# A change to a kernel

A Trainium2 kernel in raw Bass. Each change is traced through the code before it is run; then its result is given, and at the end why.

## The inputs

From the reference program:

~~~python
kernel_name = 'mk_perceiver_d2_seqx_r8_306e96'
~~~

The reference program's inputs, by name, type and shape:

~~~text
x: float32 [64, 32, 256]
ctx_2048: float32 [64, 257, 256]
itok_BxS_0_1023: int32 [64, 32]
mask_Bx1xSxS_fk0: float32 [64, 1, 32, 32]
L0_xattn_Wq: float32 [256, 256]
L0_xattn_Wk: float32 [256, 256]
L0_xattn_Wv: float32 [256, 256]
L0_xattn_Wo: float32 [256, 256]
L0_xattn_gate: float32 [1, 32, 1, 1]
L0_attn_Wq: float32 [256, 256]
L0_attn_bq: float32 [256]
L0_attn_Wk: float32 [256, 256]
L0_attn_bk: float32 [256]
L0_attn_Wv: float32 [256, 256]
L0_attn_bv: float32 [256]
L0_attn_Wo: float32 [256, 256]
L0_attn_bo: float32 [256]
L0_ffn_w1: float32 [1024, 256]
L0_ffn_g1: float32 [256]
L0_ffn_w2: float32 [1024, 256]
L0_ffn_g2: float32 [256]
L0_ffn_w3: float32 [256, 1024]
L0_ffn_g3: float32 [1024]
L1_xattn_W_kvc: float32 [256, 64]
L1_xattn_W_dq: float32 [256, 96]
L1_xattn_W_uq: float32 [96, 2048]
L1_xattn_W_qr: float32 [96, 1024]
L1_xattn_W_uk: float32 [64, 2048]
L1_xattn_W_kr: float32 [64, 64]
L1_xattn_W_uv: float32 [64, 2048]
L1_xattn_W_o: float32 [2048, 256]
L1_attn_Wq: float32 [256, 256]
L1_attn_bq: float32 [256]
L1_attn_Wk: float32 [256, 256]
L1_attn_bk: float32 [256]
L1_attn_Wv: float32 [256, 256]
L1_attn_bv: float32 [256]
L1_attn_Wo: float32 [256, 256]
L1_attn_bo: float32 [256]
L1_attn_truth_gate: float32 [1]
L1_attn_balance_gate: float32 [1]
L1_attn_order_gate: float32 [1]
L1_attn_justice_gate: float32 [1]
L1_attn_harmony_gate: float32 [1]
L1_ffn_router_w: float32 [8, 256]
L1_ffn_gate_w: float32 [8, 512, 256]
L1_ffn_up_w: float32 [8, 512, 256]
L1_ffn_down_w: float32 [8, 256, 512]
~~~

## The kernel

This version passes the check below. Parts that the changes do not touch are left out, as marked.

~~~python
from collections import namedtuple
from contextlib import ExitStack
import numpy as np
import concourse.bass as bass
from concourse import mybir
F32 = mybir.dt.float32
BF16 = mybir.dt.bfloat16
I32 = mybir.dt.int32
F16 = mybir.dt.float16
ALU = mybir.AluOpType
ACT = mybir.ActivationFunctionType
AX = mybir.AxisListType
P = 128
HID = 256
KT = HID // P
B = 64
S = 32
NT = B * S // P
BT = P // S
# ... lines 20 to 23 left out
MAGIC = 12582912.0
FMIN = float(np.finfo(np.float32).min)
# ... lines 26 to 29 left out
NE, IE = 8, 512
KVC, QC, R = 64, 96, 64
NH1 = 16
# ... lines 33 to 38 stand in the diff
MARK = 1536.0
MAGIC_MARK = MAGIC + 0x4200
class Signal:
    def __init__(self, sem, per, base=0):
        self.sem, self.per, self.base = sem, per, base
    def at(self, turn, count):
        return turn * self.per + (count + self.base)
class Chain:
    def __init__(self, sem, per):
        self.sem, self.per = sem, per
        self.turn, self.n = 0, 0
    def at(self, turn):
        self.turn, self.n = turn, 0
    def link(self, eng, ins):
        self.n += 1
        ins.then_inc(self.sem, 1)
        eng.wait_ge(self.sem, self.turn * self.per + self.n)
    def end(self):
        assert self.n == self.per, (str(self.sem), self.n, self.per)
def spread(ap, axis, n):
    v = ap.unsqueeze(axis)
    shape = list(v.shape)
    shape[axis] = n
    return v.to_broadcast(shape)
def build(nc, d, out):
# ... lines 64 to 67 left out
    def shared(name, per, turns):
        sem, base = risen[name] if name in risen else (root.enter_context(nc.semaphore(name)), 0)
        risen[name] = (sem, base + per * turns)
        return Signal(sem, per, base)
    def chain(name, per):
        return Chain(root.enter_context(nc.semaphore(name)), per)
    def keep(name, shape, dt=F32):
        return root.enter_context(nc.sbuf_tensor(name, shape, dt))
    ps = root.enter_context(nc.psum_tensor("ps", [P, 8, 512], F32))
# ... lines 77 to 102 left out
    def norm_vector(dve, n):
# ... lines 104 to 109 left out
        dve.reciprocal(rstd_all[:, :], std_all[:, :]).then_inc(rstd_ready.sem, 1)
# ... lines 111 to 114 left out
    def normed(dve, dst, t):
        return dve.tensor_scalar(dst, x_all[:, t, :], mv_all[:, t, 0:1], rstd_all[:, bass.ds(t, 1)],
                                 ALU.subtract, ALU.mult)
    x_link = chain("x_link", 1)
# ... lines 119 to 122 left out
    class Shelf:
        def __init__(self, start):
            self.top = start
        def put(self, name, shape, dt=F32):
# ... lines 127 to 133 stand in the diff
    phases = []
    def phase(make):
        with ExitStack() as mem:
            def sb(name, shape, dt=F32):
                return mem.enter_context(nc.sbuf_tensor(name, shape, dt))
# ... lines 139 to 148 left out
    def adapter_attention(sb):
# ... lines 150 to 162 left out
        xn = sb("a_xn", [P, 2, HID])
        xnT = sb("a_xnT", [P, 2, KT, P])
# ... lines 165 to 193 left out
        xn_ready, xT_psum, xT_ready = shared("xn_ready", 1, NT), shared("xT_psum", 1, NT), shared("xT_ready", 1, NT)
        qk_psum, rope_done = shared("qk_psum", 1, NT), signal("a_rope_done")
# ... lines 196 to 203 left out
        score_psum, max_ready, self_out = shared("score_psum", 4, B), shared("max_ready", 4, B), signal("a_self_out", 4)
# ... lines 205 to 218 left out
        def rows(g):
            return slice(S * (g % HA), S * (g % HA) + S)
        def sp(eng):
# ... lines 222 to 230 left out
            for b in range(B):
# ... lines 232 to 234 left out
                for r in range(HA):
                    own_rows = v_self[at:at + S, b // BT, :].rearrange("p (m r e) -> p m r e", m=KT, r=HA)
                    eng.dma_start(vbd[j][rows(r), :, rows(r)], own_rows[:, :, r, :]).then_inc(vb_loaded[j].sem, 16)
# ... lines 238 to 243 left out
        def pool(eng):
# ... lines 245 to 248 left out
            def copies(b, j, first=False):
# ... lines 250 to 253 left out
                eng.tensor_tensor(qbd[j][:, :, :, :], spread(q_all[:, :, cols], 2, HA),
                                  spread(spread(hmask[:, :], 1, KT), 3, S), ALU.mult).then_inc(self_copied.sem, 1)
            def shares(b, j):
# ... lines 257 to 259 left out
                eng.tensor_tensor(ra[j][:, :, :, :], spread(spread(rr[j][:, 0, :], 2, HA), 3, D0),
                                  spread(spread(own[:, :], 1, G0), 3, D0), ALU.mult).then_inc(ra_ready.sem, 1)
                eng.wait_ge(ra_ready.sem, ra_ready.at(b, 1))
                eng.tensor_tensor(pra[j][:, :, :, :], ra[j][:, :, :, :],
                                  spread(spread(pr[j][:, :, 2 * P], 2, HA), 3, D0), ALU.mult).then_inc(pra_ready.sem, 1)
# ... lines 265 to 276 left out
        def scalar(act):
# ... lines 278 to 280 left out
            def input_out(t, j):
                act.wait_ge(xT_psum.sem, xT_psum.at(t, 1))
                act.activation(xnT[:, j, :, :], ps[:, 0, 0:HID].rearrange("p (k c) -> p k c", k=KT),
                               ACT.Copy).then_inc(xT_ready.sem, 1)
            def self_values(t, j):
                act.wait_ge(vs_psum.sem, vs_psum.at(t, 1))
                act.activation(v_self[:, t, :], ps[:, VS_BANK[j], 0:HID], ACT.Copy).then_inc(vs_ready.sem, 1)
# ... lines 288 to 369 left out
        def vector(dve):
# ... lines 371 to 382 left out
            def rotate(t, j):
# ... lines 384 to 388 left out
                half = D0 // 2
# ... lines 390 to 491 left out
        def tensor(pe):
# ... lines 493 to 500 left out
            def turn_x(t, j):
                pe.wait_ge(xn_ready.sem, xn_ready.at(t, 1))
                pe.wait_ge(xT_ready.sem, xT_ready.at(t, 0))
                for k in range(KT):
                    ins = pe.transpose(ps[:, 0, k * P:k * P + P], xn[:, j, k * P:k * P + P], ident[:, :])
                ins.then_inc(xT_psum.sem, 1)
# ... lines 507 to 686 left out
    def self_attention(sb):
        n = 1
        NH, DH = 4, 64
        wqk, wv, wo, bqk, bvT, bo, same = b_wqk, b_wv, b_wo, b_bqk, b_bvT, b_bo, b_same
        yb = sb("b_yb", [P, HID])
        xn = sb("b_xn", [P, HID])
        xnT = sb("b_xnT", [P, KT, P])
# ... lines 694 to 703 left out
        xn_ready, xT_psum, xT_ready = shared("xn_ready", 1, NT), shared("xT_psum", 1, NT), shared("xT_ready", 1, NT)
        qk_psum, qk_ready, v_psum, v_ready = (shared("qk_psum", 1, NT), shared("qk_ready", 4, NT), shared("both_self_sub_v_psum", 1, NT),
                                              shared("both_self_exp_v_ready", 1, NT))
        s_psum, sub_done, exp_done, p_ready = (shared("s_psum", 1, NT), shared("both_ratio_ready_sub_done_r2_done", 1, NT), shared("both_scaled_exp_done_z_half", 1, NT),
                                               shared("both_ra_ready_p_ready_z_ready", 1, NT))
        pT_psum, pT_ready, o_psum, o_ready, y_psum = (shared("pT_psum", 1, NT), shared("pT_ready", 1, NT), shared("o_psum", 1, NT),
                                                      shared("both_st_psum_o_ready_kn_out", 1, NT), shared("y_psum", 1, NT))
        link = chain("b_link", 4)
        def sp(eng):
            for j in range(3):
# ... lines 714 to 720 stand in the diff
            eng.wait_ge(yb_ready.sem, yb_ready.at(0, 1))
            for t in range(NT):
                eng.wait_ge(xn_ready.sem, xn_ready.at(t, 1))
                eng.tensor_tensor(x_all[:, t, :], x_all[:, t, :], yb[:, :], ALU.add).then_inc(xb_done.sem, 1)
        def scalar(act):
# ... lines 726 to 732 left out
            def queries_out(t):
                act.wait_ge(qk_psum.sem, qk_psum.at(t, 1))
                act.wait_ge(s_psum.sem, s_psum.at(t, 0))
# ... lines 736 to 738 left out
            def values_out(t):
# ... lines 740 to 742 left out
                act.activation(v[t % 2][:, :], ps[:, 2, 0:HID], ACT.Copy).then_inc(v_ready.sem, 1)
            def absolute(m, half):
                if half == 0:
                    act.wait_ge(c_w_loaded[m].sem, c_w_loaded[m].at(1, 0))
                if m or half:
                    act.wait_ge(c_abs_sum.sem, c_abs_sum.at(0, 2 * m + half))
                act.activation(c_abs[:, :], c_wf[m][:, half * FF:half * FF + FF], ACT.Abs,
                               accum_out=c_asum[:, 2 * m + half:2 * m + half + 1]).then_inc(c_abs_sum.sem, 1)
            def exps(t):
                act.wait_ge(sub_done.sem, sub_done.at(t, 1))
                act.activation(sc[:, :, :], sc[:, :, :], ACT.Exp).then_inc(exp_done.sem, 1)
            def step(t):
                act.wait_ge(pT_psum.sem, pT_psum.at(t, 1))
# ... lines 756 to 779 left out
        def vector(dve):
            dve.wait_ge(w_loaded.sem, w_loaded.at(1, 0))
            norm_vector(dve, n)
            def front(t):
                dve.wait_ge(xT_psum.sem, xT_psum.at(t, 0))
                normed(dve, xn[:, :], t).then_inc(xn_ready.sem, 1)
            def softmax(t, first=False):
                if not first:
                    dve.wait_ge(pT_psum.sem, pT_psum.at(t, 0))
                dve.wait_ge(s_psum.sem, s_psum.at(t, 1))
# ... lines 790 to 818 left out
            def ternary(m, half):
                cols = slice(half * FF, half * FF + FF)
                dve.wait_ge(c_scale_ready.sem, c_scale_ready.at(m, 3))
                if m or half:
                    dve.wait_ge(c_wt_ready.sem, c_wt_ready.at(0, 2 * m + half))
                dve.tensor_scalar(c_neg[:, :], c_wf[m][:, cols], c_ws[:, 6, m:m + 1], None, ALU.is_lt)\
                    .then_inc(c_neg_done.sem, 1)
                dve.wait_ge(c_neg_done.sem, c_neg_done.at(0, 2 * m + half + 1))
                dve.scalar_tensor_tensor(c_wt[:, m, cols], c_wf[m][:, cols], c_ws[:, 1, m:m + 1], c_neg[:, :], ALU.is_gt,
                                         ALU.subtract).then_inc(c_wt_ready.sem, 1)
# ... lines 829 to 843 left out
        def tensor(pe):
            pe.wait_ge(w_loaded.sem, w_loaded.at(1, 0))
            def turn(t):
                pe.wait_ge(xn_ready.sem, xn_ready.at(t, 1))
# ... lines 848 to 850 left out
            def queries(t):
# ... lines 852 to 858 left out
                ins.then_inc(qk_psum.sem, 1)
# ... lines 860 to 865 left out
            def scores(t):
# ... lines 867 to 872 left out
                ins.then_inc(s_psum.sem, 1)
            def turn_weights(t):
# ... lines 875 to 877 left out
                ins.then_inc(pT_psum.sem, 1)
# ... lines 879 to 957 left out
    def ternary_ffn(sb):
# ... lines 959 to 965 left out
        am = [sb(f"c_am{j}", [P, 2]) for j in range(2)]
# ... lines 967 to 985 left out
        link, tlink = chain("c_link", 3), chain("c_tlink", 4)
# ... lines 987 to 1079 left out
        def vector(dve):
# ... lines 1081 to 1100 left out
            def largest(t, j):
                link.at(t)
                dve.wait_ge(xg_ready.sem, xg_ready.at(t, 1))
                link.link(dve, dve.tensor_reduce(am[j][:, :], xg[:, :, :], AX.X, ALU.max, apply_absolute_value=True))
# ... lines 1105 to 1144 left out
            def rounded(t):
# ... lines 1146 to 1182 left out
        def tensor(pe):
# ... lines 1184 to 1220 left out
            def fold(i):
# ... lines 1222 to 1237 left out
                elif i >= 7:
                    for a in (2 * (i - 7), 2 * (i - 7) + 1):
                        for r in range(2):
                            half = slice(64 * r, 64 * r + 64)
# ... lines 1242 to 1276 left out
    def latent_attention(sb):
# ... lines 1278 to 1281 left out
        xn = sb("d_xn", [P, 2, HID])
        xnT = sb("d_xnT", [P, 2, KT, P])
# ... lines 1284 to 1303 left out
        xn_ready, xT_psum, xT_ready = shared("xn_ready", 1, NT), shared("xT_psum", 1, NT), shared("xT_ready", 1, NT)
# ... lines 1305 to 1310 left out
        score_psum, masked, max_ready, exp_done = (shared("score_psum", 2, B), signal("d_masked", 4),
                                                   shared("max_ready", 2, B), shared("exp_done", 2, B))
# ... lines 1313 to 1363 left out
        def steps(eng, step, written_out=False):
# ... lines 1365 to 1582 left out
        def tensor(pe):
            pe.wait_ge(w_loaded.sem, w_loaded.at(1, 0))
            pe.wait_ge(d_fold_out.sem, d_fold_out.at(1, 0))
            def turn_x(t, j):
                pe.wait_ge(xn_ready.sem, xn_ready.at(t, 1))
                pe.wait_ge(xT_ready.sem, xT_ready.at(t, 0))
                for k in range(KT):
                    ins = pe.transpose(ps[:, 0, k * P:k * P + P], xn[:, j, k * P:k * P + P], ident[:, :])
                ins.then_inc(xT_psum.sem, 1)
# ... lines 1592 to 1715 left out
    def gated_attention(sb):
        n = 4
        D = 16
        NH = NH1
# ... lines 1720 to 1737 left out
        xn = sb("e_xn", [P, HID])
        xnT = sb("e_xnT", [P, KT, P])
# ... lines 1740 to 1758 left out
        half = sb("e_half", [P, NH])
# ... lines 1760 to 1764 left out
        glink, link = chain("e_glink", 3), chain("e_link", 12)
        xn_ready, xT_psum, xT_ready = shared("xn_ready", 1, NT), shared("xT_psum", 1, NT), shared("xT_ready", 1, NT)
        qk_psum, qk_ready = shared("qk_psum", 1, NT), shared("qk_ready", 3 * KT, NT)
# ... lines 1768 to 1770 left out
        s_psum, kn_psum, sc_ready = shared("s_psum", 2, NT), shared("k_psum", 1, NT), shared("both_nhT_ready_sc_ready", 1, NT)
# ... lines 1772 to 1777 left out
        pT_psum, pT_ready, o_psum = shared("pT_psum", 1, NT), shared("pT_ready", 1, NT), shared("o_psum", 1, NT)
# ... lines 1779 to 1823 left out
        def scalar(act):
# ... lines 1825 to 1829 left out
            def turned(t):
                act.wait_ge(xT_psum.sem, xT_psum.at(t, 1))
                act.activation(xnT[:, :, :], ps[:, X_BANK, 0:HID].rearrange("p (k c) -> p k c", k=KT), ACT.Copy)\
                    .then_inc(xT_ready.sem, 1)
# ... lines 1834 to 1896 left out
        def vector(dve):
# ... lines 1898 to 1928 left out
            def step(t, prev=True, more=True, more2=True):
# ... lines 1930 to 1968 left out
                dve.tensor_tensor(f[:, :, :], tt[:, :, :], spread(rc[:, LOW, :], 2, S), ALU.add).then_inc(exp_in.sem, 1)
# ... lines 1970 to 1979 left out
        def tensor(pe):
# ... lines 1981 to 1985 left out
            def turn_x(t):
                pe.wait_ge(xn_ready.sem, xn_ready.at(t, 1))
                for k in range(KT):
                    ins = pe.transpose(ps[:, X_BANK, k * P:k * P + P], xn[:, k * P:k * P + P], ident[:, :])
                ins.then_inc(xT_psum.sem, 1)
            def project(t):
# ... lines 1992 to 1998 left out
                ins.then_inc(qk_psum.sem, 1)
# ... lines 2000 to 2008 left out
            def score(t, half):
# ... lines 2010 to 2016 left out
                ins.then_inc(s_psum.sem, 1)
                if half == 0:
                    pe.wait_ge(s_psum.sem, s_psum.at(t, 1))
# ... lines 2020 to 2028 left out
            def turn_p(t):
# ... lines 2030 to 2033 left out
                ins.then_inc(pT_psum.sem, 1)
# ... lines 2035 to 2097 left out
    def experts(sb):
        n = 5
        IK = IE // P
        TOP_K = 2
        EPS = 1e-5
        SETS = TILES // 2
        wt = f_wt
        wr = sb("f_wr", [P, KT, NE])
        lower = sb("f_lower", [P, NE, NE])
# ... lines 2107 to 2113 stand in the diff
        xn_low = xn[:, :, :].bitcast(F16)
        xnT = [sb(f"f_xnT{j}", [P, 2, KT, P]) for j in range(2)]
        am = sb("f_am", [P, NT])
        xs = sb("f_xs", [P, NT])
        xi = sb("f_xi", [P, NT])
        xs3 = sb("f_xs3", [P, NT])
        rows = sb("f_rows", [P, 2, NT, ROW], I32)
        rows_h = rows[:, :, :, :].bitcast(F16)
        rows_f = rows[:, :, :, :].bitcast(F32)
        top = sb("f_top", [P, NT])
        lg = sb("f_lg", [P, NT, NE])
        ex = sb("f_ex", [P, NT, NE])
        tot = sb("f_tot", [P, NT])
        prob = sb("f_prob", [P, NT, NE])
        gt = sb("f_gt", [P, NT, NE, NE])
        eq = sb("f_eq", [P, NT, NE, NE])
        rank = sb("f_rank", [P, NT, NE])
        chosen16 = sb("f_chosen16", [P, NT, NE], BF16)
        pick = sb("f_pick", [P, 2, NT, NE])
        picked = sb("f_picked", [P, 2, NT, NE])
        got = sb("f_got", [P, 4, 2, NT])
        counts16 = sb("f_counts16", [P, P], BF16)
        ct = sb("f_ct", [P, NE])
        before = sb("f_before", [P, NE, NE])
        first = sb("f_first", [P, NE])
        slot = sb("f_slot", [P, NT, NE])
        index = sb("f_index", [P, 2, NT], I32)
# ... lines 2141 to 2146 stand in the diff
        rg = [sb(f"f_rg{j}", [P, IE]) for j in range(2)]
        rg2 = [sb(f"f_rg2{j}", [P, IE]) for j in range(2)]
        act_ = [sb(f"f_act{j}", [P, 2, IE]) for j in range(2)]
        ams = [sb(f"f_ams{j}", [P, 5, 2]) for j in range(4)]
        nh = [sb(f"f_nh{j}", [P, 2, IE]) for j in range(2)]
        nhT = [sb(f"f_nhT{j}", [P, 2, IK, P], BF16) for j in range(2)]
        ys = [sb(f"f_ys{j}", [P, 2, HID]) for j in range(2)]
# ... lines 2154 to 2171 stand in the diff
        max_done, size_done, nh_done = signal("f_max_done"), signal("f_size_done"), signal("f_nh_done")
        hT_psum, hT_ready, y_psum = signal("f_hT_psum"), signal("f_hT_ready"), shared("y_psum", 1, SETS)
        y_even, y_odd = signal("f_y_even"), signal("f_y_odd")
# ... lines 2175 to 2185 stand in the diff
                if u >= 4:
# ... lines 2187 to 2194 stand in the diff
                eng.dma_start(yab[:, t, :, :], y_store[:, :].rearrange("(s t p) c -> p t s c", s=2, p=P)[:, t, :, :])\
                    .then_inc(y_back[t // 4].sem, 16)
# ... lines 2197 to 2199 left out
        def pool(eng):
            eng.memset(magic_mark[:, :], MAGIC_MARK).then_inc(consts_ready.sem, 1)
# ... lines 2202 to 2219 stand in the diff
                for k in range(2):
                    eng.indirect_dma_start(y_store[:, :],
                                           bass.IndirectOffsetOnAxis(tile_in[u % HELD][:, k, ROW - 1:ROW], 0),
                                           ys[u % 2][:, k, :], None, bounds_check=2 * B * S - 1, oob_is_err=False)\
                        .then_inc(y_sent[u % 2].sem, 16)
        def scalar(act):
            norm_scalar(act, n)
            act.wait_ge(consts_ready.sem, consts_ready.at(1, 0))
            def turned(q):
                act.wait_ge(xT_psum.sem, xT_psum.at(q, 1))
                if q >= 2:
                    act.wait_ge(lg_psum.sem, lg_psum.at(q - 2, 1))
                act.activation(xnT[q % 2][:, :, :, :].rearrange("p t k c -> p (t k c)"), ps[:, q % 2, :], ACT.Copy)\
                    .then_inc(xT_ready.sem, 1)
            def rounds(t):
# ... lines 2235 to 2258 stand in the diff
                    act.wait_ge(up_psum.sem, up_psum.at(u - 1, 0))
                act.activation(nxT[u % 2][:, :, :, :].rearrange("p t k c -> p (t k c)"), psh[:, 0, 0:4 * P],
# ... lines 2261 to 2293 left out
        def vector(dve):
            norm_vector(dve, n)
            w3 = f_ws[:, 0, :].rearrange("p (e k) -> p e k", k=3)
            ec_link.link(dve, dve.tensor_tensor(ec[:, 0, :], w3[:, :, 0], w3[:, :, 0], ALU.mult))
            ec_link.link(dve, dve.tensor_tensor(ec[:, 0, :], ec[:, 0, :], w3[:, :, 1], ALU.mult))
            ec_link.link(dve, dve.tensor_scalar(ec[:, 1, :], w3[:, :, 2], 1.0 / 127.0, None, ALU.mult))
            ec_link.end()
            def largest(q):
# ... lines 2302 to 2370 stand in the diff
                    dve.wait_ge(sq_done.sem, sq_done.at(u, k + 1))
                    if k == 0 and u >= 2:
# ... lines 2373 to 2375 left out
            def scales(u):
                a = ams[u % 4]
                factors = tile_in[u % HELD][:, :, :].bitcast(F32)
# ... lines 2379 to 2420 left out
        def tensor(pe):
            pe.wait_ge(tables_in.sem, tables_in.at(1, 0))
            def turn_x(q):
                pe.wait_ge(xn_ready.sem, xn_ready.at(2 * q + 2, 0))
                if q >= 2:
                    pe.wait_ge(xT_ready.sem, xT_ready.at(q - 1, 0))
                for k in range(2):
                    for c in range(KT):
                        at = (k * KT + c) * P
                        ins = pe.transpose(ps[:, q % 2, at:at + P], xn[:, 2 * q + k, c * P:c * P + P], ident[:, :])
                ins.then_inc(xT_psum.sem, 1)
            def route(q):
                pe.wait_ge(xT_ready.sem, xT_ready.at(q, 1))
# ... lines 2434 to 2459 stand in the diff
                for k in range(2):
                    for c in range(KT):
# ... lines 2462 to 2485 left out
            def down(u, both):
# ... lines 2487 to 2490 left out
                for k in range(2):
                    for c in range(IK):
                        ins = pe.matmul(ps[:, (7, 1)[k], 0:HID], lhsT=nhT[u % 2][:, k, c, :],
                                        rhs=wt[:, bass.ds(both[k] + 2, 1), c * HID:c * HID + HID], start=(c == 0),
# ... lines 2495 to 2501 stand in the diff
                        for k in range(2)]
            experts_of = {0: owners(0)}
            for u in range(SETS + 2):
                if u < SETS:
                    up(u, 0, experts_of[u][0])
                    up(u, 1, experts_of[u][1])
                if u + 1 < SETS:
# ... lines 2509 to 2536 left out
    def _(act):
        act.wait_ge(const_loaded.sem, const_loaded.at(1, 0))
        act.activation(ident16[:, :], ident[:, :], ACT.Copy).then_inc(ident16_ready.sem, 1)
        act.activation(identh[:, :], ident[:, :], ACT.Copy).then_inc(ident16_ready.sem, 1)
# ... lines 2541 to 2556 left out
def tables():
# ... lines 2558 to 2568 left out
    half = R // 2
    inv = 1.0 / 10000.0 ** (np.arange(half, dtype=np.float32) / half)
    for name, length in (("d_krope", LC), ("d_qrope", S)):
        ang = (np.arange(length, dtype=np.float32)[:, None] * inv).T
        c, s = np.cos(ang), np.sin(ang)
        flat = np.ones((KVC, length), np.float32)
        t[name] = np.stack([np.concatenate([flat, c, c]), np.concatenate([0 * flat, s, -s])], 1)
    t["e_head"] = (p // S)[:, None] == np.arange(BT)[None, :]
    t["e_odd"] = (p % S // 16)[:, None] == np.arange(2)[None, :]
    t["e_bonus"] = np.broadcast_to(np.arange(S) / S * 0.05, (P, S))
    t["f_lower"] = np.broadcast_to(np.tril(np.ones((NE, NE)), -1), (P, NE, NE))
# ... lines 2580 to 2586 stand in the diff
    n = {k: np.asarray(v) for k, v in i.items()}
    def rows(w, p=P):
        return w.reshape(-1, p, w.shape[-1]).transpose(1, 0, 2)
# ... lines 2590 to 2592 left out
    o["a_wqk"] = np.stack([rows(wq), rows(wk)], 1)
    o["a_wv"] = rows(n["L0_xattn_Wv"])
    o["a_wo"] = rows(n["L0_xattn_Wo"])
# ... lines 2596 to 2615 left out
    at = np.arange(HID).reshape(KT, BT, 2, 16)
    packed = (16 * (4 * (at // 32 % BT) + 2 * (at // P) + at // 16 % 2) + at % 16).reshape(-1)
# ... lines 2618 to 2647 left out
~~~

## The check

Each version is built for the chip and then run in the instruction-level simulator with its race detector on. The run must end, and the outputs must be finite and agree with the reference within bounds. A version can fail by a data race, a semaphore race, a deadlock, NaN or inf, wrong values, a read of memory that it has not written, or a refusal by the build. The simulator fills memory that was never written with NaN and refuses most reads of bytes that still belong to an earlier tile. The race detector takes semaphore waits and drains, with what follows from them, as order. Queue order serves between TensorE's matmuls and transposes, except in the row-tile case below; on another engine it does not order a compute instruction's write after an earlier compute instruction's read, whatever the distance. It also counts as data races, when nothing orders them, two engines on one PSUM bank and 32-partition quadrant, reads included; two matmuls from different row tiles of one tiling mode into one bank and quadrant; and two Pool instructions in which different Q7 cores both read or both write the same 16 partitions, the cores being counted from each operand's start partition. A wait on an engine's compute instruction covers its earlier compute instructions. Most reads of SBUF or PSUM bytes last written under another tensor's name are refused, padding included.

## Change 1, to the kernel above

~~~diff
--- before.py
+++ after.py
@@ -33,6 +33,8 @@
 G1 = NH1 // HA
 LAYERS = 6
 TILES = 40
+REGION = 16
+STORED = 8 * REGION + 8
 ROW = HID // 2 + 4
 NOWHERE = 1 << 14
 PACK = 512.0
@@ -127,7 +129,7 @@
             at, width = self.top, 2 if dt == BF16 else 4
             self.top = at + (int(np.prod(shape[1:])) * width + 31) // 32 * 32
             return nc.alloc_sbuf_tensor_at(name, shape, dt, offset=at)
-    row_store = nc.dram_tensor("f_row_store", [TILES * P, ROW], I32)
+    row_store = nc.dram_tensor("f_row_store", [STORED * P, ROW], I32)
     y_store = nc.dram_tensor("f_y_store", [2 * B * S, HID], F32)
     f_goes = keep("f_goes", [P, 2, NT], I32)
     blank_stored = signal("f_blank_stored", 16)
@@ -714,7 +716,7 @@
                 eng.dma_start(c_wf[j][:, :], d["c_w"][:, j, :]).then_inc(c_w_loaded[j].sem, 16)
             eng.dma_start(c_g12[:, :, :], d["c_g12"].partition_broadcast(P)).then_inc(c_g12_loaded.sem, 16)
             eng.dma_start(c_g3[:, :], d["c_g3"].partition_broadcast(P)).then_inc(c_g3_loaded.sem, 16)
-            eng.dma_start(row_store[:, :].rearrange("(k p) c -> p k c", p=P), spread(d["f_blank"], 1, TILES))\
+            eng.dma_start(row_store[:, :].rearrange("(k p) c -> p k c", p=P), spread(d["f_blank"], 1, STORED))\
                 .then_inc(blank_stored.sem, 16)
         ABS_AT, MEAN_AT, TERNARY_AT = 4, 6, 8
         def pool(eng):
@@ -2107,7 +2109,7 @@
         place = sb("f_place", [P, P + P + NE])
         place16 = sb("f_place16", [P, P + P + NE], BF16)
         ones16 = sb("f_ones16", [P, P], BF16)
-        numbers = sb("f_numbers", [P, TILES])
+        numbers = sb("f_numbers", [P, TILES + NE])
         magic_mark = sb("f_magic_mark", [P, 1])
         ec = sb("f_ec", [P, 2, NE])
         xn = sb("f_xn", [P, NT, HID])
@@ -2141,6 +2143,9 @@
         ended = sb("f_ended", [P, TILES, NE - 1])
         owner = sb("f_owner", [P, TILES])
         owner_i = sb("f_owner_i", [P, TILES], I32)
+        spare = sb("f_spare", [P, NE])
+        at_tile = sb("f_at_tile", [P, TILES])
+        at_tile_i = sb("f_at_tile_i", [P, TILES], I32)
         HELD = 6
         tile_in = [sb(f"f_tile_in{j}", [P, 2, ROW], I32) for j in range(HELD)]
         nxT = [sb(f"f_nxT{j}", [P, 2, KT, P], BF16) for j in range(2)]
@@ -2154,18 +2159,18 @@
         yab = sb("f_yab", [P, NT, 2, HID])
         tables_in = shared("w_loaded", 16 * 5, 1)
         consts_ready, place_ready = shared("both_scaled_exp_done_z_half", 2, 1), shared("qk_ready", 1, 1)
-        ec_link, size_link = chain("f_ec_link", 3), chain("f_size_link", 6)
-        route_link, size_link2 = chain("f_route_link", 26), chain("f_size_link2", 3)
+        ec_link, size_link = chain("f_ec_link", 3), chain("f_size_link", 12)
+        route_link, size_link2 = chain("f_route_link", 92), chain("f_size_link2", 3)
         xn_ready, xT_psum, xT_ready = shared("xn_ready", 1, NT), shared("xT_psum", 1, 8), shared("xT_ready", 1, 8)
-        lg_psum, am_ready, size_ready = shared("qk_psum", 1, 8), shared("max_ready", 1, 8), shared("both_ms_done_dif_done", 1, 2)
+        lg_psum, am_ready, size_ready = shared("qk_psum", 1, 8), shared("max_ready", 1, 8), shared("both_ms_done_dif_done", 1, 4)
         rounded, copied, marked = shared("ot_ready", 1, NT), shared("pT_ready", 1, NT), shared("oT_ready", 1, 1)
-        lg_in, lg_exp, chosen_ready = (shared("both_nh_ready_ln_in", 1, 1), shared("both_nhT_psum_ln_done", 1, 1),
-                                       shared("both_ra_ready_p_ready_z_ready", 1, 1))
-        count_psum, count_ready, place_psum = shared("s_psum", 1, 1), shared("both_nhT_ready_sc_ready", 1, 1), shared("pT_psum", 1, 1)
-        index_ready, owner_ready, scales_ready = (shared("both_hs_in_u_done_nxf_ready", 1, 1), shared("both_h_ready_exp_done", 1, 1),
-                                                  shared("both_hs_done_kn_ready_kf_ready", 1, 2))
+        lg_in, lg_exp, chosen_ready = (shared("both_nh_ready_ln_in", 1, 4), shared("both_nhT_psum_ln_done", 1, 4),
+                                       shared("both_ra_ready_p_ready_z_ready", 1, 4))
+        count_psum, count_ready, place_psum = shared("s_psum", 1, 4), shared("both_nhT_ready_sc_ready", 1, 4), shared("pT_psum", 1, 4)
+        index_ready, owner_ready, scales_ready = (shared("both_hs_in_u_done_nxf_ready", 1, 4), shared("both_h_ready_exp_done", 3, 1),
+                                                  shared("both_hs_done_kn_ready_kf_ready", 1, 4))
         rows_out = signal("f_rows_out", 16)
-        tile_loaded = [shared(name, 16, SETS // 4) for name in ("ctx_loaded0", "ctx_loaded1", "vb_loaded0", "vb_loaded1")]
+        tile_loaded = [shared(name, 32, SETS // 4) for name in ("ctx_loaded0", "ctx_loaded1", "vb_loaded0", "vb_loaded1")]
         nxT_psum, nxT_ready = shared("nxT_psum", 1, SETS), shared("nxT_ready", 1, SETS)
         up_psum = shared("both_up_psum_t_done", 2, SETS)
         rg_done, sq_done, a_done = signal("f_rg_done", 2), signal("f_sq_done", 2), signal("f_a_done", 2)
@@ -2175,11 +2180,14 @@
         y_sent = [signal(f"f_y_sent{j}", 32) for j in range(2)]
         y_back = [shared(f"c_w_loaded{j}", 16, 4) for j in range(3)] + [shared("c_g3_loaded", 16, 4)]
         one_added, x_final = shared("v_out", 1, NT), signal("f_x_final")
-        QB = 4
+        GROUPS, GT = 4, 4
+        LOGIT_BANK = (2, 5, 6, 7)
         def sp(eng):
             for dst, name in ((wr, "f_wr"), (lower, "f_lower"), (place, "f_place"), (numbers, "f_numbers"),
                               (f_goes, "f_goes")):
                 eng.dma_start(dst[:], d[name]).then_inc(tables_in.sem, 16)
+            stored = row_store[:, :].rearrange("(n p) c -> p n c", p=P)
+            eng.wait_ge(owner_ready.sem, owner_ready.at(0, 3))
             eng.wait_ge(rows_out.sem, rows_out.at(2 * NT, 0))
             for u in range(SETS):
                 j = u % HELD
@@ -2187,8 +2195,10 @@
                     eng.wait_ge(tile_loaded[u % 4].sem, tile_loaded[u % 4].at(u // 4, 0))
                 if u >= HELD:
                     eng.wait_ge(y_sent[u % 2].sem, y_sent[u % 2].at((u - HELD) // 2 + 1, 0))
-                eng.dma_start(tile_in[j][:, :, :], row_store[2 * u * P:2 * (u + 1) * P, :].rearrange("(k p) c -> p k c", k=2))\
-                    .then_inc(tile_loaded[u % 4].sem, 16)
+                for k in range(2):
+                    place_of = eng.value_load(at_tile_i[0:1, 2 * u + k:2 * u + k + 1], min_val=0, max_val=STORED - 1)
+                    eng.dma_start(tile_in[j][:, k:k + 1, :], stored[:, bass.ds(place_of, 1), :])\
+                        .then_inc(tile_loaded[u % 4].sem, 16)
             for j in range(2):
                 eng.wait_ge(y_sent[j].sem, y_sent[j].at(SETS // 2, 0))
             for t in range(NT):
@@ -2202,18 +2212,16 @@
             eng.memset(ones16[:, :], 1.0).then_inc(consts_ready.sem, 1)
             eng.wait_ge(tables_in.sem, tables_in.at(1, 0))
             eng.tensor_copy(rows[:, :, :, ROW - 2:ROW], spread(f_goes[:, :, :], 3, 2)).then_inc(marked.sem, 1)
-            for t in range(NT):
-                eng.wait_ge(rounded.sem, rounded.at(t, 1))
-                eng.tensor_copy(rows_h[:, :, t, 0:HID], spread(xn_low[:, t, 0:2 * HID:2], 1, 2)).then_inc(copied.sem, 1)
             eng.wait_ge(marked.sem, marked.at(0, 1))
-            eng.wait_ge(copied.sem, copied.at(NT, 0))
             eng.wait_ge(blank_stored.sem, blank_stored.at(1, 0))
-            eng.wait_ge(scales_ready.sem, scales_ready.at(0, 2))
-            eng.wait_ge(index_ready.sem, index_ready.at(0, 1))
-            for s in range(2):
-                for t in range(NT):
-                    eng.indirect_dma_start(row_store[:, :], bass.IndirectOffsetOnAxis(index[:, s, t:t + 1], 0),
-                                           rows[:, s, t, :], None).then_inc(rows_out.sem, 16)
+            for g in range(GROUPS):
+                eng.wait_ge(copied.sem, copied.at(GT * g + GT, 0))
+                eng.wait_ge(scales_ready.sem, scales_ready.at(g, 1))
+                eng.wait_ge(index_ready.sem, index_ready.at(g, 1))
+                for s in range(2):
+                    for t in range(GT * g, GT * g + GT):
+                        eng.indirect_dma_start(row_store[:, :], bass.IndirectOffsetOnAxis(index[:, s, t:t + 1], 0),
+                                               rows[:, s, t, :], None).then_inc(rows_out.sem, 16)
             for u in range(SETS):
                 eng.wait_ge(y_even.sem, y_even.at(u, 1))
                 eng.wait_ge(y_odd.sem, y_odd.at(u, 1))
@@ -2235,24 +2243,33 @@
                 act.wait_ge(xT_psum.sem, xT_psum.at(t // 2, 1))
                 act.activation(xn[:, t, :], xn[:, t, :], ACT.Identity, bias=magic_mark[:, 0:1],
                                scale=xi[:, t:t + 1]).then_inc(rounded.sem, 1)
-            for q in range(4):
-                turned(q)
+            def packed(t):
+                act.wait_ge(rounded.sem, rounded.at(t, 1))
+                act.activation(rows_h[:, :, t, 0:HID], spread(xn_low[:, t, 0:2 * HID:2], 1, 2), ACT.Copy)\
+                    .then_inc(copied.sem, 1)
+            def exponents(g):
+                act.wait_ge(lg_in.sem, lg_in.at(g, 1))
+                act.activation(ex[:, GT * g:GT * g + GT, :], lg[:, GT * g:GT * g + GT, :], ACT.Exp).then_inc(lg_exp.sem, 1)
+            def counts_out(g):
+                act.wait_ge(count_psum.sem, count_psum.at(g, 1))
+                rows_of = GT * NE * (g + 1)
+                act.activation(counts16[0:rows_of, :], ps[0:rows_of, 3, 0:P], ACT.Copy).then_inc(count_ready.sem, 1)
+            turned(0)
+            turned(1)
             act.wait_ge(tables_in.sem, tables_in.at(1, 0))
             act.activation(place16[:, :], place[:, :], ACT.Copy).then_inc(place_ready.sem, 1)
-            act.wait_ge(size_ready.sem, size_ready.at(0, 1))
-            for q in range(4, 8):
-                rounds(2 * (q - 4))
-                turned(q)
-                rounds(2 * (q - 4) + 1)
-            act.wait_ge(size_ready.sem, size_ready.at(0, 2))
-            for t in range(8, 12):
-                rounds(t)
-            act.wait_ge(lg_in.sem, lg_in.at(0, 1))
-            act.activation(ex[:, :, :], lg[:, :, :], ACT.Exp).then_inc(lg_exp.sem, 1)
-            for t in range(12, NT):
-                rounds(t)
-            act.wait_ge(count_psum.sem, count_psum.at(0, 1))
-            act.activation(counts16[:, :], ps[:, 3, 0:P], ACT.Copy).then_inc(count_ready.sem, 1)
+            for g in range(GROUPS):
+                act.wait_ge(size_ready.sem, size_ready.at(g, 1))
+                for t in range(GT * g, GT * g + GT):
+                    rounds(t)
+                if g < 3:
+                    turned(2 * g + 2)
+                    turned(2 * g + 3)
+                exponents(g)
+                for t in range(GT * g, GT * g + GT - 1):
+                    packed(t)
+                counts_out(g)
+                packed(GT * g + GT - 1)
             def inputs_out(u):
                 act.wait_ge(nxT_psum.sem, nxT_psum.at(u, 1))
                 if u >= 2:
@@ -2302,69 +2319,87 @@
                 dve.wait_ge(xn_ready.sem, xn_ready.at(2 * q + 2, 0))
                 dve.tensor_reduce(am[:, 2 * q:2 * q + 2], xn[:, 2 * q:2 * q + 2, :], AX.X, ALU.max,
                                   apply_absolute_value=True).then_inc(am_ready.sem, 1)
-            def sizes(h):
-                half = slice(8 * h, 8 * h + 8)
-                dve.wait_ge(am_ready.sem, am_ready.at(QB * h + QB, 0))
-                size_link.link(dve, dve.tensor_scalar(xs[:, half], am[:, half], EPS, 1.0 / 127.0, ALU.max, ALU.mult))
-                dve.reciprocal(xi[:, half], xs[:, half]).then_inc(size_ready.sem, 1)
-                size_link.link(dve, dve.tensor_tensor(xs3[:, half], xs[:, half], xs[:, half], ALU.mult))
-                size_link.link(dve, dve.tensor_tensor(xs3[:, half], xs3[:, half], xs[:, half], ALU.mult))
-            for q in range(8):
-                for k in range(2):
-                    normed(dve, xn[:, 2 * q + k, :], 2 * q + k).then_inc(xn_ready.sem, 1)
-                if q >= 1:
-                    largest(q - 1)
-                if q == QB:
-                    sizes(0)
-            largest(7)
-            sizes(1)
+            def sizes(g):
+                four = slice(GT * g, GT * g + GT)
+                dve.wait_ge(am_ready.sem, am_ready.at(2 * g + 2, 0))
+                size_link.link(dve, dve.tensor_scalar(xs[:, four], am[:, four], EPS, 1.0 / 127.0, ALU.max, ALU.mult))
+                dve.reciprocal(xi[:, four], xs[:, four]).then_inc(size_ready.sem, 1)
+                size_link.link(dve, dve.tensor_tensor(xs3[:, four], xs[:, four], xs[:, four], ALU.mult))
+                size_link.link(dve, dve.tensor_tensor(xs3[:, four], xs3[:, four], xs[:, four], ALU.mult))
+            def inputs(g):
+                for t in range(GT * g, GT * g + GT):
+                    normed(dve, xn[:, t, :], t).then_inc(xn_ready.sem, 1)
+                for q in (2 * g, 2 * g + 1):
+                    largest(q)
+                sizes(g)
             rl = route_link
-            dve.wait_ge(lg_psum.sem, lg_psum.at(8, 0))
-            logits = ps[:, 2, 0:NT * NE].rearrange("p (t e) -> p t e", e=NE)
-            rl.link(dve, dve.tensor_reduce(top[:, :], logits, AX.X, ALU.max))
-            dve.tensor_tensor(lg[:, :, :], logits, spread(top[:, :], 2, NE), ALU.subtract).then_inc(lg_in.sem, 1)
-            dve.wait_ge(lg_exp.sem, lg_exp.at(0, 1))
-            rl.link(dve, dve.tensor_reduce(tot[:, :], ex[:, :, :], AX.X, ALU.add))
-            rl.link(dve, dve.reciprocal(tot[:, :], tot[:, :]))
-            rl.link(dve, dve.tensor_tensor(prob[:, :, :], ex[:, :, :], spread(tot[:, :], 2, NE), ALU.mult))
-            pj, pi = spread(prob[:, :, :], 2, NE), spread(prob[:, :, :], 3, NE)
-            dve.wait_ge(tables_in.sem, tables_in.at(1, 0))
-            dve.tensor_tensor(gt[:, :, :, :], pj, pi, ALU.is_gt)
-            rl.link(dve, dve.tensor_tensor(eq[:, :, :, :], pj, pi, ALU.is_equal))
-            rl.link(dve, dve.tensor_tensor(eq[:, :, :, :], eq[:, :, :, :], spread(lower[:, :, :], 1, NT), ALU.mult))
-            rl.link(dve, dve.tensor_tensor(gt[:, :, :, :], gt[:, :, :, :], eq[:, :, :, :], ALU.add))
-            rl.link(dve, dve.tensor_reduce(rank[:, :, :], gt[:, :, :, :], AX.X, ALU.add))
-            dve.tensor_scalar(chosen16[:, :, :], rank[:, :, :], TOP_K - 0.5, None, ALU.is_lt).then_inc(chosen_ready.sem, 1)
-            dve.tensor_scalar(pick[:, 0, :, :], rank[:, :, :], 0.0, None, ALU.is_equal)
-            rl.link(dve, dve.tensor_scalar(pick[:, 1, :, :], rank[:, :, :], 1.0, None, ALU.is_equal))
-            def take(q, what):
-                rl.link(dve, dve.tensor_tensor(picked[:, :, :, :], pick[:, :, :, :], what, ALU.mult))
-                rl.link(dve, dve.tensor_reduce(got[:, q, :, :], picked[:, :, :, :], AX.X, ALU.add))
-            take(1, spread(prob[:, :, :], 1, 2))
-            take(2, spread(spread(ec[:, 0, :], 1, NT), 1, 2))
-            dve.tensor_tensor(rows_f[:, :, :, ROW - 4], got[:, 2, :, :], spread(xs3[:, :], 1, 2), ALU.mult)\
-                .then_inc(scales_ready.sem, 1)
-            dve.wait_ge(place_psum.sem, place_psum.at(0, 1))
+            def route(g):
+                four = slice(GT * g, GT * g + GT)
+                dve.wait_ge(lg_psum.sem, lg_psum.at(2 * g + 2, 0))
+                logits = ps[:, LOGIT_BANK[g], GT * NE * g:GT * NE * (g + 1)].rearrange("p (t e) -> p t e", e=NE)
+                rl.link(dve, dve.tensor_reduce(top[:, four], logits, AX.X, ALU.max))
+                dve.tensor_tensor(lg[:, four, :], logits, spread(top[:, four], 2, NE), ALU.subtract).then_inc(lg_in.sem, 1)
+                dve.wait_ge(lg_exp.sem, lg_exp.at(g, 1))
+                rl.link(dve, dve.tensor_reduce(tot[:, four], ex[:, four, :], AX.X, ALU.add))
+                rl.link(dve, dve.reciprocal(tot[:, four], tot[:, four]))
+                rl.link(dve, dve.tensor_tensor(prob[:, four, :], ex[:, four, :], spread(tot[:, four], 2, NE), ALU.mult))
+                pj, pi = spread(prob[:, four, :], 2, NE), spread(prob[:, four, :], 3, NE)
+                if g == 0:
+                    dve.wait_ge(tables_in.sem, tables_in.at(1, 0))
+                dve.tensor_tensor(gt[:, four, :, :], pj, pi, ALU.is_gt)
+                rl.link(dve, dve.tensor_tensor(eq[:, four, :, :], pj, pi, ALU.is_equal))
+                rl.link(dve, dve.tensor_tensor(eq[:, four, :, :], eq[:, four, :, :], spread(lower[:, :, :], 1, GT), ALU.mult))
+                rl.link(dve, dve.tensor_tensor(gt[:, four, :, :], gt[:, four, :, :], eq[:, four, :, :], ALU.add))
+                rl.link(dve, dve.tensor_reduce(rank[:, four, :], gt[:, four, :, :], AX.X, ALU.add))
+                dve.tensor_scalar(chosen16[:, four, :], rank[:, four, :], TOP_K - 0.5, None, ALU.is_lt)\
+                    .then_inc(chosen_ready.sem, 1)
+                dve.tensor_scalar(pick[:, 0, four, :], rank[:, four, :], 0.0, None, ALU.is_equal)
+                rl.link(dve, dve.tensor_scalar(pick[:, 1, four, :], rank[:, four, :], 1.0, None, ALU.is_equal))
+            def take(g, q, what):
+                four = slice(GT * g, GT * g + GT)
+                rl.link(dve, dve.tensor_tensor(picked[:, :, four, :], pick[:, :, four, :], what, ALU.mult))
+                rl.link(dve, dve.tensor_reduce(got[:, q, :, four], picked[:, :, four, :], AX.X, ALU.add))
+            def factors_of(g):
+                four = slice(GT * g, GT * g + GT)
+                take(g, 1, spread(prob[:, four, :], 1, 2))
+                take(g, 2, spread(spread(ec[:, 0, :], 1, GT), 1, 2))
+                take(g, 3, spread(spread(ec[:, 1, :], 1, GT), 1, 2))
+                rl.link(dve, dve.tensor_tensor(tot[:, four], got[:, 1, 0, four], got[:, 1, 1, four], ALU.add))
+                rl.link(dve, dve.reciprocal(tot[:, four], tot[:, four]))
+                rl.link(dve, dve.tensor_tensor(got[:, 1, :, four], got[:, 1, :, four], spread(tot[:, four], 1, 2), ALU.mult))
+                dve.tensor_tensor(rows_f[:, :, four, ROW - 4], got[:, 2, :, four], spread(xs3[:, four], 1, 2), ALU.mult)
+                dve.tensor_tensor(rows_f[:, :, four, ROW - 3], got[:, 1, :, four], got[:, 3, :, four], ALU.mult)\
+                    .then_inc(scales_ready.sem, 1)
+            def places(g):
+                four = slice(GT * g, GT * g + GT)
+                dve.wait_ge(place_psum.sem, place_psum.at(g, 1))
+                rl.link(dve, dve.tensor_tensor(slot[:, four, :],
+                                               ps[:, 4, GT * NE * g:GT * NE * (g + 1)].rearrange("p (t e) -> p t e", e=NE),
+                                               spread(numbers[:, TILES:TILES + NE], 1, GT), ALU.add))
+                take(g, 0, spread(slot[:, four, :], 1, 2))
+                dve.tensor_copy(index[:, :, four], got[:, 0, :, four]).then_inc(index_ready.sem, 1)
+            inputs(0)
+            inputs(1)
+            for g in range(GROUPS):
+                route(g)
+                factors_of(g)
+                places(g)
+                if g + 2 < GROUPS:
+                    inputs(g + 2)
             count = ps[:, 4, P:P + NE]
             rl.link(dve, dve.tensor_scalar(ct[:, :], count, 1.0 / P, (P - 1.0) / P - 0.5 + 0.5 / P, ALU.mult, ALU.add))
             rl.link(dve, dve.tensor_scalar(ct[:, :], ct[:, :], MAGIC, None, ALU.add))
+            dve.tensor_scalar(spare[:, :], ct[:, :], MAGIC + REGION, -1.0, ALU.subtract, ALU.mult)
             rl.link(dve, dve.scalar_tensor_tensor(before[:, :, :], spread(ct[:, :], 1, NE), MAGIC, lower[:, :, :],
                                                   ALU.subtract, ALU.mult))
             rl.link(dve, dve.tensor_reduce(first[:, :], before[:, :, :], AX.X, ALU.add))
-            rl.link(dve, dve.scalar_tensor_tensor(slot[:, :, :], spread(first[:, :], 1, NT), float(P),
-                                                  ps[:, 4, 0:P].rearrange("p (t e) -> p t e", e=NE), ALU.mult, ALU.add))
-            take(0, spread(slot[:, :, :], 1, 2))
-            dve.tensor_copy(index[:, :, :], got[:, 0, :, :]).then_inc(index_ready.sem, 1)
-            dve.tensor_tensor(ended[:, :, :], spread(numbers[:, :], 2, NE - 1), spread(first[:, 1:NE], 1, TILES),
-                              ALU.is_ge).then_inc(owner_ready.sem, 1)
-            take(3, spread(spread(ec[:, 1, :], 1, NT), 1, 2))
-            rl.link(dve, dve.tensor_tensor(tot[:, :], got[:, 1, 0, :], got[:, 1, 1, :], ALU.add))
-            rl.link(dve, dve.reciprocal(tot[:, :], tot[:, :]))
-            rl.link(dve, dve.tensor_tensor(got[:, 1, :, :], got[:, 1, :, :], spread(tot[:, :], 1, 2), ALU.mult))
-            dve.tensor_tensor(rows_f[:, :, :, ROW - 3], got[:, 1, :, :], got[:, 3, :, :], ALU.mult)\
-                .then_inc(scales_ready.sem, 1)
+            rl.link(dve, dve.tensor_tensor(ended[:, :, :], spread(numbers[:, 0:TILES], 2, NE - 1),
+                                           spread(first[:, 1:NE], 1, TILES), ALU.is_ge))
             rl.link(dve, dve.tensor_reduce(owner[:, :], ended[:, :, :], AX.X, ALU.add))
             dve.tensor_scalar(owner_i[:, :], owner[:, :], 3.0, None, ALU.mult).then_inc(owner_ready.sem, 1)
+            rl.link(dve, dve.tensor_tensor(ended[:, :, :], ended[:, :, :], spread(spare[:, 0:NE - 1], 1, TILES), ALU.mult))
+            rl.link(dve, dve.tensor_reduce(at_tile[:, :], ended[:, :, :], AX.X, ALU.add))
+            dve.tensor_tensor(at_tile_i[:, :], at_tile[:, :], numbers[:, 0:TILES], ALU.add).then_inc(owner_ready.sem, 2)
             rl.end()
             def products(u):
                 for k in range(2):
@@ -2434,26 +2469,43 @@
                 for k in range(2):
                     at = (2 * q + k) * NE
                     for c in range(KT):
-                        ins = pe.matmul(ps[:, 2, at:at + NE], lhsT=xnT[q % 2][:, k, c, :], rhs=wr[:, c, :],
+                        ins = pe.matmul(ps[:, LOGIT_BANK[q // 2], at:at + NE], lhsT=xnT[q % 2][:, k, c, :], rhs=wr[:, c, :],
                                         start=(c == 0), stop=(c == KT - 1))
                 ins.then_inc(lg_psum.sem, 1)
+            chosen = chosen16[:, :, :].rearrange("p t e -> p (t e)")
+            def place_rows(g):
+                mine, upto = slice(GT * NE * g, GT * NE * (g + 1)), GT * NE * (g + 1)
+                pe.wait_ge(chosen_ready.sem, chosen_ready.at(g, 1))
+                if g == 0:
+                    pe.wait_ge(place_ready.sem, place_ready.at(0, 1))
+                    pe.wait_ge(consts_ready.sem, consts_ready.at(1, 0))
+                pe.matmul(ps[0:upto, 3, 0:P], lhsT=chosen[:, 0:upto], rhs=ones16[:, :], start=True, stop=True)\
+                    .then_inc(count_psum.sem, 1)
+                pe.matmul(ps[:, 4, mine], lhsT=place16[:, 0:P], rhs=chosen[:, mine], start=True, stop=False)
+                pe.wait_ge(count_ready.sem, count_ready.at(g, 1))
+                ins = pe.matmul(ps[:, 4, mine], lhsT=counts16[0:upto, :],
+                                rhs=place16[0:upto, P + GT * NE * g:P + GT * NE * (g + 1)], start=False, stop=True)
+                if g == GROUPS - 1:
+                    ins = pe.matmul(ps[:, 4, P:P + NE], lhsT=counts16[:, :], rhs=place16[:, 2 * P:2 * P + NE],
+                                    start=True, stop=True)
+                ins.then_inc(place_psum.sem, 1)
             turn_x(0)
-            for q in range(8):
-                if q < 7:
-                    turn_x(q + 1)
-                route(q)
-            chosen = chosen16[:, :, :].rearrange("p t e -> p (t e)")
-            pe.wait_ge(chosen_ready.sem, chosen_ready.at(0, 1))
-            pe.wait_ge(place_ready.sem, place_ready.at(0, 1))
-            pe.wait_ge(consts_ready.sem, consts_ready.at(1, 0))
-            pe.matmul(ps[:, 3, 0:P], lhsT=chosen, rhs=ones16[:, :], start=True, stop=True).then_inc(count_psum.sem, 1)
-            pe.matmul(ps[:, 4, 0:P], lhsT=place16[:, 0:P], rhs=chosen, start=True, stop=False)
-            pe.wait_ge(count_ready.sem, count_ready.at(0, 1))
-            pe.matmul(ps[:, 4, 0:P], lhsT=counts16[:, :], rhs=place16[:, P:2 * P], start=False, stop=True)
-            pe.matmul(ps[:, 4, P:P + NE], lhsT=counts16[:, :], rhs=place16[:, 2 * P:2 * P + NE], start=True, stop=True)\
-                .then_inc(place_psum.sem, 1)
+            turn_x(1)
+            route(0)
+            turn_x(2)
+            route(1)
+            turn_x(3)
+            route(2)
+            route(3)
+            for g in range(GROUPS):
+                place_rows(g)
+                if g + 2 < GROUPS:
+                    turn_x(2 * g + 4)
+                    turn_x(2 * g + 5)
+                    route(2 * g + 4)
+                    route(2 * g + 5)
             def turn_in(u):
-                pe.wait_ge(tile_loaded[u % 4].sem, tile_loaded[u % 4].at(u // 4, 16))
+                pe.wait_ge(tile_loaded[u % 4].sem, tile_loaded[u % 4].at(u // 4, 32))
                 if u >= 1:
                     pe.wait_ge(nxT_ready.sem, nxT_ready.at(u - 1, 1))
                 values = tile_in[u % HELD][:, :, :].bitcast(F16)
@@ -2495,7 +2547,7 @@
                                         stop=(c == IK - 1))
                 ins.then_inc(y_psum.sem, 1)
             pe.wait_ge(ident16_ready.sem, ident16_ready.at(0, 2))
-            pe.wait_ge(owner_ready.sem, owner_ready.at(0, 2))
+            pe.wait_ge(owner_ready.sem, owner_ready.at(0, 3))
             turn_in(0)
             def owners(u):
                 return [pe.value_load(owner_i[0:1, 2 * u + k:2 * u + k + 1], min_val=0, max_val=3 * (NE - 1))
@@ -2580,7 +2632,7 @@
     q = np.arange(P)
     same, earlier = (q % NE)[:, None] == (q % NE)[None, :], (q // NE)[:, None] < (q // NE)[None, :]
     t["f_place"] = np.concatenate([p[:, None] < p[None, :], same & earlier, (q % NE)[:, None] == np.arange(NE)[None, :]], 1)
-    t["f_numbers"] = np.broadcast_to(np.arange(TILES), (P, TILES))
+    t["f_numbers"] = np.broadcast_to(np.concatenate([np.arange(TILES), np.arange(NE) * REGION * P]), (P, TILES + NE))
     t["d_keyno"] = np.broadcast_to(np.arange(LC), (P, LC))
     return {k: f32(v) for k, v in t.items()}
 def layouts(i):
~~~

### Trace

1. Hunks in order.
 - New constants `REGION = 16` and `STORED = 136`. `row_store` grows from 40 to 136 tiles of rows, and the blank DMA covers all of them.
 - `numbers` widens to 48 columns. New `spare`, `at_tile`, `at_tile_i`.
 - Chain totals become 12 and 92. Several shared signals now have 4 turns, `owner_ready` has 3 per turn, `tile_loaded` has 32.
 - SP waits for `owner_ready` and loads each tile from a register-held place.
 - Pool loses the fp16 row copies and scatters per group.
 - ACT gains `packed`, `exponents`, `counts_out`. DVE routing is split into four groups of four tiles.
 - PE puts logits in banks 2, 5, 6, 7, and `place_rows(g)` uses banks 3 and 4.
 - The `f_numbers` table gains `e * 2048`.

2. Chain counts. `route` links top, tot, reciprocal, prob, eq, eq, gt, rank, pick: 9. `factors_of` has three takes of 2 plus 3: 9. `places` has 1 + 2 = 3. Four groups give 84. The tail links ct, ct, before, first, ended, owner, ended, at_tile: 8. The total is 92, matching the constant. `sizes` has 3 links by 4 groups = 12, also matching.

3. Start-up order. PE runs turn_x(0), turn_x(1), route(0), turn_x(2), route(1), turn_x(3), route(2), route(3). ACT runs turned(0), turned(1), place16, rounds 0..3 after `size_ready` 1, turned(2), turned(3), exponents(0). turn_x(2) needs `xn_ready` 6 and `xT_ready` 1, and DVE gives 8 in inputs(0), inputs(1) with no foreign wait. turned(2) needs `lg_psum` 1 and turned(3) needs 2, from route(0) and route(1). This part moves.

4. Middle trip: is there a cycle at g=1? ACT's turned(4) needs `xT_psum` 5. PE reaches turn_x(4) after place_rows(0), which needs chosen_ready 1 from DVE and count_ready 1 from ACT's counts_out(0). Both are issued before the points in question. turn_x(4) then needs `xn_ready` 10, from inputs(2) after places(0), which needs only place_psum 1. turn_x(5) needs `xT_ready` 4, reached by turned(3) at g=0. DVE route(1) needs `lg_psum` 4, already given, and its `lg_exp` 2 comes after turned(5), which needs only turn_x(5). No cycle.

5. Last trip. DVE route(3) needs `lg_psum` 8. PE issues route(7) before place_rows(2), after turned(7) in ACT's g=2. ACT's g=3 skips turned, and rounds 12..15 need `size_ready` 4 from inputs(3) and `xT_psum` 8. inputs(3) precedes DVE route(2). Every group ends.

6. Does PE write a logits bank while DVE reads it? Group g reads `LOGIT_BANK[g]` only after `lg_psum.at(2 * g + 2, 0)`, when all four of its tiles are written, and later groups use other banks. Reuse by up and down follows `owner_ready.at(0, 3)`, signalled after every DVE logits read.

7. Bank 4: place_rows(g+1) writes while places(g) might read. The write sits behind `chosen_ready.at(g+1, 1)`, incremented by DVE after the linked `slot` of group g. Closed. Bank 3: count matmul g+1 follows `count_ready.at(g, 1)`, fired by the ACT read. `counts16`: ACT's rewrite at g+1 waits for count_psum(g+1), an instruction behind the PE reader of g, and the Trainium skill's PSUM page has matmuls completing in program order.

8. Partial-height matmuls. For g=0 the second accumulate has K=32 from partition 0, behind a K=128 matmul into the same columns. Might this be a row-tile race? All operands start at partition 0. K=32 and K=128 are not different row tiles of one tiling mode, and equal modes meet at the same row tile. The output covers 128 partitions, so `start=True` clears all four quadrants; earlier groups' data stays, since only bits are cleared. For group 3, `upto` is 128.

9. Arithmetic of the places. `same & earlier` over rows 0:upto includes every earlier tile of all groups up to g, so the in-expert rank is right. Counts are at most 128, exact in bf16. The index is at most 7*2048+2047 = 16383, below 17408 rows.

10. Tile address. `spare` = 16 - n_e, from `ct` = MAGIC + n, exact in fp32. For a tile of expert E, the sum over e<E plus the tile is 16E + tile - first[E]. Each n_e is at most 16, as a token picks an expert once. n totals at least 32, so first[7] is at least 16 and tile 39 lands at 112+23 = 135 at most, which equals `STORED - 1`. Tail tiles read blank rows that the blank DMA wrote.

11. Same-engine order on DVE. `gt` (unlinked) is followed by linked `eq`. `spare` is followed by linked `before` ahead of its use. `ended` is rewritten only after the linked `owner` reduce. `tot` is rewritten after linked prob. `picked` is rewritten after a linked reduce. First use of `numbers` and `lower` follows the tables_in wait at g==0.

12. Is `packed` legal and exact? It reads the low halves of `xn`, fp16 patterns near 0x4200, normal numbers around 3.0, so an fp32 trip preserves them. It waits for `rounded.at(t, 1)`. It fills words 0..127; Pool marks 130..131, DVE 128..129. Pool waits for copied 4g+4, scales, index and marked before group g. Later groups write other t columns, so no in-flight scatter source is touched.

13. Rounding in place: is `xn` still being read? PE's readers are behind `xT_psum`, DVE's `largest` behind `size_ready`. Closed for each t.

14. Loads. Two DMAs of 16 give 32 per set, and turn_in waits for count 32. SP waits for the previous set on that semaphore before refilling, so no full count is met early by another set's engines. The scatters total 32 by 16, matching `rows_out.at(2 * NT, 0)`. Value loads follow owner_ready 3. The waits inside `scales(u)` are left out and unjudged.

15. `owner_ready` gets 1 and then 2. A wait for 3 needs both. The Trainium skill's overview says compute semaphores increment by 1; whether an increment of 2 is refused is not shown. The printed code has no other step above 1 on a compute instruction, so this stays a residual risk. SBUF growth is 384 B.

16. Weighing. No certain fault was found. The riskiest new access is the register-addressed read of `row_store`, closed by `rows_out.at(2 * NT, 0)`, `owner_ready.at(0, 3)` and the bound of 135. Residual doubts are the increment of 2, 40 value loads on SP, and the K=32 accumulate. The version should pass.

Verdict before the run: it passes the check (chance of passing: 80 in 100).

### Result

The version passed the check. It also gave the right result on a Trainium2 chip.

## Why change 1 passed

A near version failed with a data race:

~~~text
PsumBankConflict: PSUM bank conflict (core 0): DVE READ(ps) and the earlier PE WRITE(ps) both use PSUM bank 2, partitions 0-31, and nothing orders them: the earlier instruction is PE instruction #7959 and engine DVE is only synchronized with PE instructions through #7951.
Prior Instruction I-14448 :  PE Matmult out=[dt.float32@ps_set+1064:[[4096, 128], [1, 8]]] in=[dt.float32@f_wr_set+8:[[16, 128], [1, 8]], dt.float32@f_xnT0_set+384:[[512, 128], [1, 128]]] start_tensor_calc=False stop_tensor_calc=True tile_size=(128, 128) tile_position=(0, 0)  update:S[qk_psum]++1
[cut]
~~~

From that version to this one:

~~~diff
--- before.py
+++ after.py
@@ -2182,4 +2182,5 @@
         one_added, x_final = shared("v_out", 1, NT), signal("f_x_final")
         GROUPS, GT = 4, 4
+        LOGIT_BANK = (2, 5, 6, 7)
         def sp(eng):
             for dst, name in ((wr, "f_wr"), (lower, "f_lower"), (place, "f_place"), (numbers, "f_numbers"),
@@ -2336,5 +2337,5 @@
                 four = slice(GT * g, GT * g + GT)
                 dve.wait_ge(lg_psum.sem, lg_psum.at(2 * g + 2, 0))
-                logits = ps[:, 2, GT * NE * g:GT * NE * (g + 1)].rearrange("p (t e) -> p t e", e=NE)
+                logits = ps[:, LOGIT_BANK[g], GT * NE * g:GT * NE * (g + 1)].rearrange("p (t e) -> p t e", e=NE)
                 rl.link(dve, dve.tensor_reduce(top[:, four], logits, AX.X, ALU.max))
                 dve.tensor_tensor(lg[:, four, :], logits, spread(top[:, four], 2, NE), ALU.subtract).then_inc(lg_in.sem, 1)
@@ -2469,5 +2470,5 @@
                     at = (2 * q + k) * NE
                     for c in range(KT):
-                        ins = pe.matmul(ps[:, 2, at:at + NE], lhsT=xnT[q % 2][:, k, c, :], rhs=wr[:, c, :],
+                        ins = pe.matmul(ps[:, LOGIT_BANK[q // 2], at:at + NE], lhsT=xnT[q % 2][:, k, c, :], rhs=wr[:, c, :],
                                         start=(c == 0), stop=(c == KT - 1))
                 ins.then_inc(lg_psum.sem, 1)
~~~

The easiest break is DVE reading one group's logits while PE runs ahead into the next group. Before its first read of the logits, DVE `route(g)` waits only for `lg_psum.at(2 * g + 2, 0)`. PE issues `route(2)` with no wait on DVE's reads of group 0. What keeps this right is `LOGIT_BANK = (2, 5, 6, 7)`: group g is read from its own bank, and later groups write others.

The near version put every group in `ps[:, 2, ...]`. Its message names PE writing `ps_set+1064`, which is bank 2 (1024) plus column 40. That is tile 5, the second tile of `route(2)`, and `f_xnT0_set+384` agrees (k = 1, c = 1). DVE was ordered only through #7951. Four transposes of `turn_x(3)` and four matmuls of `route(2)` lead from there to #7959, so #7951 is likely the last matmul of `route(1)` and the read is likely that of group 0's logits.

The columns differ, 0 to 31 against 40 to 47, but the rule goes by bank and quadrant. The message applies it, and the Trainium skill's PSUM page says disjoint columns of one bank still collide, with a hardware error on trn2. The near version on a chip: not run.

Before the change one bank sufficed, because DVE waited for `lg_psum.at(8, 0)`, after all routing matmuls.

The trace in hindsight. The forecast was right. Step 6 decided it: group g is read after its four tiles are written, later groups use other banks, and reuse comes after `owner_ready.at(0, 3)`. Recounts agree: 4 × 21 + 8 = 92 links, 4 × 3 = 12, highest index 16383 below 17408 rows, highest place 112 + 23 = 135, 384 bytes added, 40 value loads. Step 4 says that `turned(5)` needs only turn_x(5), but it also waits for `lg_psum` 4, which `route(3)` has already given. The pass settles for this build and simulator, and the chip run for the chip's result, the three doubts of step 16: the increment of 2, the 40 loads and the K=32 accumulate. Step 14 left the waits inside `scales(u)` unjudged, as they are left out. Step 15 rightly left the increment of 2 open, since no printed rule says whether it is refused.

To carry over. When one batched PSUM stage is split into groups so that TensorE can fill group g+1 while VectorE reads group g, check that groups in flight together use different banks or different 32-partition quadrants, or that a wait orders the read before the next write; disjoint columns of one bank and quadrant are not enough.
